# A change to a kernel

A Trainium2 kernel in raw Bass. Each change is traced through the code before it is run; then its result is given, and at the end why.

## The inputs

From the reference program:

~~~python
kernel_name = 'mk_adj_ffn_d1_adj_r2_e4d03a'
~~~

The reference program's inputs, by name, type and shape:

~~~text
x: float32 [16, 512, 256]
adj: float32 [16, 512, 512]
L0_gnn_W1: float32 [512, 256]
L0_gnn_b1: float32 [512]
L0_gnn_gamma: float32 [512]
L0_gnn_beta: float32 [512]
L0_gnn_W2: float32 [256, 512]
L0_gnn_b2: float32 [256]
L0_ffn_weight: float32 [256, 256]
~~~

## The kernel

This version passes the check below. Parts that the changes do not touch are left out, as marked.

~~~python
import concourse.bass as bass
from concourse import mybir
from concourse.alu_op_type import AluOpType as ALU
from contextlib import ExitStack
def adjacency_gnn_then_fp8_ffn(nc, x, adj, W1, b1, gamma, beta, W2, b2, ffn_w, out):
    FP32, FP16, BF16, U32 = mybir.dt.float32, mybir.dt.float16, mybir.dt.bfloat16, mybir.dt.uint32
    ACT = mybir.ActivationFunctionType
    AX = mybir.AxisListType
    ALL_REDUCE_MAX = bass.bass_isa.ReduceOp.max
    PART = 128
    G, C, D = x.shape
    F = W1.shape[0]
    TILES = C // PART
    DT = D // PART
    FT = F // PART
    assert (TILES, DT, FT) == (4, 2, 4) and G % 2 == 0 and G >= 6 and W2.shape == (D, F) and ffn_w.shape == (D, D)
    PAIRS = TILES // 2
    EPS = 1e-5
    FP8_MAX = 448.0
    AMAX_FLOOR = 1e-12
    SMALLEST = 1.2e-38
    M_SCALE = 64.0
    Z_DOWN = 1.0 / 16.0
    Z_SCALE = M_SCALE * Z_DOWN
    W_SCALE = 256.0
# ... lines 26 to 31 stand in the diff
    U_STRIDE = D + 2
    x_dram = x.rearrange("g (p k) d -> g p k d", k=TILES)
    adj_dram = adj.rearrange("g (p k) e -> g p k e", k=TILES)
    out_dram = out.rearrange("g (p k) d -> g p k d", k=TILES)
    edge_w_dram = adj[:, 0, :]
    with ExitStack() as ctx:
        def sb(name, shape, dt):
            return ctx.enter_context(nc.sbuf_tensor(name, shape, dt))
        rows = sb("rows", [PART, 240], FP32)
        taken = [0]
        def small(*shape):
            size = 1
            for s in shape:
                size *= s
            at, taken[0] = taken[0], taken[0] + size
            part = rows[:, at:at + size]
            return part if len(shape) == 1 else part.rearrange("p (a b) -> p a b", b=shape[1])
        def sem(name):
            return ctx.enter_context(nc.semaphore(name))
        x1 = sb("x1", [PART, G, TILES, D], FP32)
        v = sb("v", [PART, G, TILES, D], FP32)
        w1_hi = sb("w1_hi", [PART, DT, F], FP16)
        w1_lo = sb("w1_lo", [PART, DT, F], FP16)
        w2_hi = sb("w2_hi", [PART, FT, D], FP16)
        w2_lo = sb("w2_lo", [PART, FT, D], FP16)
        wq = sb("wq", [PART, DT, D], BF16)
        b1_all = sb("b1_all", [PART, F], FP32)
        b2_all = sb("b2_all", [PART, D], FP32)
        gamma_col = sb("gamma_col", [PART, FT], FP32)
        beta_col = sb("beta_col", [PART, FT], FP32)
        ident = sb("ident", [PART, PART], FP32)
        ident16 = sb("ident16", [PART, PART], FP16)
        ident_bf = sb("ident_bf", [PART, PART], BF16)
        bias_row = sb("bias_row", [PART, PAIRS, D], FP16)
# ... lines 66 to 68 left out
        adj_in = sb("adj_in", [PART, TILES, C], FP32)
# ... lines 70 to 100 left out
        dinv = small(TILES)
        dinv1 = small(TILES)
        dinv2 = [small(TILES) for p in range(2)]
# ... lines 104 to 115 left out
        v_amax = small(G)
        w_amax = small(4)
        w_amax_all = small(4)
        w_safe = small(4)
        w_pow2 = small(4)
        w_inv = small(4)
# ... lines 122 to 127 stand in the diff
        w2_raw = setup[:, 1024:2048].rearrange("p (k f) -> p k f", k=DT)
# ... lines 129 to 145 stand in the diff
        q_nat = [HT[p][:, 0:2, :].rearrange("p a b -> p (a b)").bitcast(BF16) for p in range(2)]
        qT = [HT[p][:, 2:4, :].bitcast(BF16) for p in range(2)]
        bank = [ctx.enter_context(nc.psum_tensor(f"bank{i}", [PART, 512], FP32)) for i in range(8)]
        p_banks = [bank[0], bank[1], bank[2], bank[0]]
        p2_banks = [bank[1], bank[2], bank[0], bank[1]]
        o_banks = [bank[2], bank[0], bank[1], bank[2]]
# ... lines 152 to 157 left out
        y_banks = [[bank[0], bank[1]], [bank[2], bank[3]]]
        qT_banks = [bank[6], bank[7]]
        x_in, adj_fetched = sem("x_in"), sem("adj_fetched")
        w1_in, w2_in, ffn_in, edge_in, vec_in = sem("w1_in"), sem("w2_in"), sem("ffn_in"), sem("edge_in"), sem("vec_in")
        ident_zero, ident_done, consts_done, ident16_done = sem("ident_zero"), sem("ident_done"), sem("consts_done"), sem("ident16_done")
        edge_rows_zero, edge_rows_T, setup_vec = sem("edge_rows_zero"), sem("edge_rows_T"), sem("setup_vec")
# ... lines 164 to 173 stand in the diff
        H_done, HT_psum, HT_done, edge_w_copied = sem("H_done"), sem("HT_psum"), sem("HT_done"), sem("edge_w_copied")
        p_psum, binv_done, m_hi_done, m_lo_done = sem("p_psum"), sem("binv_done"), sem("m_hi_done"), sem("m_lo_done")
        z_psum, z_hi_done, z_lo_done = sem("z_psum"), sem("z_hi_done"), sem("z_lo_done")
        d_psum, dve_chain = sem("d_psum"), sem("dve_chain")
        a_psum, a_done, relu_done, mean_done, sq_done = sem("a_psum"), sem("a_done"), sem("relu_done"), sem("mean_done"), sem("sq_done")
        h_var_done, h_rstd_done, h_shift_done = sem("h_var_done"), sem("h_rstd_done"), sem("h_shift_done")
# ... lines 180 to 190 left out
        def wait(eng, semaphore, count):
            if isinstance(count, int) and count <= 0:
                return
            eng.wait_ge(semaphore, count)
# ... lines 195 to 202 left out
        def run_ffn_steps(eng, step):
            for n in range(2):
                step(n, n % 2, n)
            with eng.Fori(2, G - 3, 2) as n:
                step(n, 0, None)
# ... lines 208 to 214 stand in the diff
        def _(sp):
            sp.dma_start(x1[:, 0, :, :], x_dram[0]).then_inc(x_in, 16)
# ... lines 217 to 226 stand in the diff
            with sp.Fori(0, G) as g:
                sp.wait_ge(y_done, (g + 1) * PAIRS)
                sp.dma_start(out_dram[bass.ds(g, 1)].rearrange("g p k d -> p g k d"), x1[:, bass.ds(g, 1), :, :]).then_inc(out_stored, 16)
            sp.wait_ge(out_stored, 16 * G)
        @block.gpsimd
        def _(pool):
# ... lines 233 to 238 left out
            nc.gpsimd.memset(one_by_f[:, :], 1.0 / F).then_inc(consts_done, 1)
            nc.gpsimd.memset(u_hi[:, :, D:U_STRIDE], 1.0).then_inc(consts_done, 1)
            nc.gpsimd.memset(bias_lhs[:, :], X_SCALE).then_inc(consts_done, 1)
            pool.wait_ge(consts_done, 5)
            def x_inverse_std(g):
                pool.wait_ge(x_moments, g + 1)
# ... lines 245 to 254 stand in the diff
                base = x1[:, bass.ds(g, 1), :, :].rearrange("p g k d -> p (g k) d")
                nc.gpsimd.tensor_tensor(base, base, u[:, :, :], ALU.add).then_inc(base_done, 1)
            def fetch_edge_w(g):
                wait(pool, d_psum, g)
                nc.gpsimd.tensor_copy(edge_w_now[:, :, :], edge_w[:, :, bass.ds(g, 1), :].rearrange("p k g c -> p (k g) c")).then_inc(edge_w_copied, 1)
# ... lines 260 to 272 left out
            def v_inverse_std(g):
                pool.wait_ge(v_moments, g + 1)
                nc.gpsimd.tensor_tensor(v_var[:, :], v_mv[:, :, 1], eps_col[:, :], ALU.add).then_inc(v_var_done, 1)
                nc.gpsimd.tensor_scalar(v_neg_mean[:, :], v_mv[:, :, 0], -1.0, 0.0, ALU.mult, ALU.add).then_inc(v_var_done, 1)
                pool.wait_ge(v_var_done, 2 * (g + 1))
                nc.gpsimd.tensor_tensor(v_rstd[:, :], v_var[:, :], minus_half[:, :], ALU.pow).then_inc(v_rstd_done, 1)
# ... lines 279 to 297 stand in the diff
            pool.wait_ge(row_amax_done, 1)
            nc.gpsimd.partition_all_reduce(ffn_scale[:, 1:2], ffn_scale[:, 0:1], PART, ALL_REDUCE_MAX).then_inc(all_amax_done, 1)
            def ffn_step(n, par, at):
                if live(at, 0):
                    pool.wait_ge(q_sum_done, n + 1)
                    wait(pool, qT_psum, n - 1)
# ... lines 304 to 306 left out
        def _(act):
# ... lines 308 to 310 left out
            act.dma_start(b2_all[:, :], b2.partition_broadcast(PART)).then_inc(vec_in, 16)
            with nc.allow_non_contiguous_dma(reason="two short vectors, once"):
                act.dma_start(gamma_col[:, :], gamma.rearrange("(k p) -> p k", p=PART)).then_inc(vec_in, 16)
                act.dma_start(beta_col[:, :], beta.rearrange("(k p) -> p k", p=PART)).then_inc(vec_in, 16)
            def u_high(g):
                act.wait_ge(u_done, TILES * (g + 1))
# ... lines 317 to 330 stand in the diff
                            nc.scalar.activation(m_hi[:, j, :], p_banks[j][:, 0:D], ACT.Copy, scale=binv64[:, j:j + 1]).then_inc(m_hi_done, 1)
# ... lines 332 to 341 stand in the diff
                        nc.scalar.activation(v[:, bass.ds(n - 2, 1), t, :].rearrange("p g d -> p (g d)"), x1[:, bass.ds(n - 2, 1), t, :].rearrange("p g d -> p (g d)"), ACT.Identity,
                                             bias=v_shift[:, t:t + 1], scale=v_rstd[:, t:t + 1]).then_inc(v_done, 1)
                if live(at, -1):
                    act.wait_ge(xw_psum, PAIRS * (n - 1) + 1)
                    nc.scalar.activation(xw_hi[:, 0:2, :].rearrange("p a d -> p (a d)"), x_banks[0][:, :], ACT.Copy, scale=X_DOWN).then_inc(xw_hi_done, 1)
# ... lines 347 to 371 left out
            def magnitude(g, par, first):
                if not first:
                    act.wait_ge(q_rounder_done, g - 1)
                nc.scalar.activation(q_abs[par], v[:, bass.ds(g, 1), :, :].rearrange("p g k d -> p (g k d)"), ACT.Abs,
                                     scale=ffn_scale[:, 4:5]).then_inc(q_abs_done, 1)
# ... lines 377 to 388 left out
        def _(dve):
            chain = [0]
            def link(ins, k=1):
                chain[0] += k
                ins.then_inc(setup_vec, 1)
                dve.wait_ge(setup_vec, chain[0])
# ... lines 395 to 400 left out
            def x_statistics(g):
                dve.wait_ge(x_in, 16 * (g + 1))
                nc.vector.memset(dve_gate[:, 0:1], 0.0)
                for t in range(TILES):
                    nc.vector.bn_stats(x_six[:, t, :], x1[:, bass.ds(g, 1), t, :].rearrange("p g d -> p (g d)")).then_inc(x_six_done, 1)
                dve.wait_ge(x_six_done, TILES * (g + 1))
                nc.vector.memset(dve_gate[:, 1:2], 0.0)
                for t in range(TILES):
                    ins = nc.vector.bn_aggr(x_mv[:, t, :], x_six[:, t, :])
                ins.then_inc(x_moments, 1)
            def make_u(g):
                dve.wait_ge(x_rstd_done, g + 1)
                wait(dve, base_done, g)
                for t in range(TILES):
                    nc.vector.tensor_scalar(u[:, t, :], x1[:, bass.ds(g, 1), t, :].rearrange("p g d -> p (g d)"),
                                            x_mv[:, t, 0:1], x_rstd[:, t:t + 1], ALU.subtract, ALU.mult).then_inc(u_done, 1)
            def make_mask(g, par):
# ... lines 418 to 425 stand in the diff
            nc.vector.tensor_copy(edge_w[:, :, :, 0], edge_cols).then_inc(edge_w_done, 1)
            dve.wait_ge(edge_w_done, 1)
            link(nc.vector.tensor_tensor(edge_rest, edge_cols, edge_w[:, :, :, 0], ALU.subtract))
            nc.vector.tensor_copy(edge_w[:, :, :, 1], edge_rest).then_inc(edge_w_done, 1)
# ... lines 430 to 487 stand in the diff
                    nc.vector.tensor_copy(HT[par][:, 2 * j:2 * j + 2, :].rearrange("p a c -> p (a c)"),
                                          ht_banks[j][:, :].bitcast(FP16)).then_inc(HT_done, 1)
                def m_low(j):
                    dve.wait_ge(m_hi_done, TILES * n + j + 1)
                    nc.vector.scalar_tensor_tensor(m_lo[:, j, :], p_banks[j][:, 0:D], binv64[:, j:j + 1], m_hi[:, j, :],
                                                   ALU.mult, ALU.subtract).then_inc(m_lo_done, 1)
                def h_low(t):
                    dve.wait_ge(hT_hi_done, TILES * (n - 1) + t + 1)
                    nc.vector.tensor_tensor(hT_lo[:, t, :], t_banks[t][:, :], hT_hi[:, t, :], ALU.subtract).then_inc(hT_lo_done, 1)
                def invert_count(j):
                    dve.wait_ge(p_psum, TILES * n + j + 1)
# ... lines 499 to 508 stand in the diff
                if live(at, -2):
                    nc.vector.bn_stats(v_six[:, TILES - 1, :], x1[:, bass.ds(n - 2, 1), TILES - 1, :].rearrange("p g d -> p (g d)")).then_inc(v_six_done, 1)
                    dve.wait_ge(v_six_done, TILES * (n - 1))
                    nc.vector.memset(dve_gate[:, 2:3], 0.0)
# ... lines 513 to 520 stand in the diff
                        nc.vector.scalar_tensor_tensor(z_lo[:, k, :], z_banks[k][:, :], Z_DOWN, z_hi[:, k, :],
                                                       ALU.mult, ALU.subtract).then_inc(z_lo_done, 1)
                if live(at, 1):
                    make_u(n + 1)
                if live(at, 0):
                    dve.wait_ge(d_psum, n + 1)
                    nc.vector.tensor_reduce(deg[:, :], d_bank[:, 0:TILES * W_PAD].rearrange("p (k c) -> p k c", c=W_PAD), AX.X, ALU.add).then_inc(deg_steps, 1)
                    dve.wait_ge(deg_steps, 4 * n + 1)
                    nc.vector.tensor_scalar(deg_pos[:, :], deg[:, :], 0.0, None, ALU.is_gt)
                    nc.vector.tensor_scalar(deg_safe[:, :], deg[:, :], SMALLEST, None, ALU.max).then_inc(deg_steps, 1)
                    dve.wait_ge(deg_steps, 4 * n + 2)
                    nc.vector.reciprocal(deg_inv[:, :], deg_safe[:, :]).then_inc(deg_steps, 1)
# ... lines 533 to 540 stand in the diff
                        nc.vector.tensor_reduce(v_amax[:, bass.ds(n - 2, 1)], v[:, bass.ds(n - 2, 1), :, :].rearrange("p g k d -> p (g k) d"), AX.XY, ALU.max, apply_absolute_value=True).then_inc(v_amax_done, 1)
                    if live(at, -1):
                        dve.wait_ge(xw_hi_done, PAIRS * (n - 1) + q + 1)
                        nc.vector.scalar_tensor_tensor(xw_lo[:, 2 * q:2 * q + 2, :].rearrange("p a d -> p (a d)"), x_banks[q][:, :], X_DOWN,
# ... lines 545 to 552 stand in the diff
                    dve.wait_ge(relu_done, TILES * (n + 1))
                    nc.vector.tensor_scalar(h_neg_mean[:, :], h_sum[:, :], -1.0 / F, None, ALU.mult).then_inc(mean_done, 1)
                if live(at, -1):
                    for t in range(TILES):
                        dve.wait_ge(m2_hi_done, TILES * (n - 1) + t + 1)
                        nc.vector.scalar_tensor_tensor(m_lo[:, t, :], p2_banks[t][:, 0:D], binv[1 - par][:, t:t + 1], m_hi[:, t, :],
# ... lines 559 to 566 stand in the diff
                            dve.wait_ge(x1_done, TILES * (n - 1) + t)
                        dve.wait_ge(o_psum, TILES * (n - 1) + t + 1)
                        nc.vector.scalar_tensor_tensor(row[t], o_banks[t][:, 0:D], dinv2[1 - par][:, t:t + 1], row[t],
                                                       ALU.mult, ALU.add).then_inc(x1_done, 1)
                        if t >= 1:
                            nc.vector.bn_stats(v_six[:, t - 1, :], row[t - 1]).then_inc(v_six_done, 1)
# ... lines 573 to 604 left out
        def _(pe):
            pe.wait_ge(ident_done, 1)
            pe.wait_ge(edge_in, 16)
            for k in range(TILES):
                ins = nc.tensor.transpose(bank[7][:, PART * k:PART * (k + 1)], edge_rows[:, PART * k:PART * (k + 1)], ident[:, :])
            ins.then_inc(edge_rows_T, 1)
            pe.wait_ge(w1_in, 16)
            for k in range(DT):
# ... lines 613 to 639 stand in the diff
                        for e in range(2):
                            for t in range(TILES):
                                ins = nc.tensor.transpose(
                                    ht_banks[j][:, :].bitcast(FP16)[:, C * e + PART * t:C * e + PART * (t + 1)],
# ... lines 644 to 651 stand in the diff
                    else:
                        pe.wait_ge(m_lo_done, TILES * n + 1)
                    for k in range(TILES):
                        nc.tensor.matmul(p_banks[j][:, 0:D + 1], mask[:, k, PART * j:PART * (j + 1)], u_hi[:, k, 0:D + 1],
                                         start=(k == 0), stop=False)
                        ins = nc.tensor.matmul(p_banks[j][:, 0:D], mask[:, k, PART * j:PART * (j + 1)], u_lo[:, k, :],
                                               start=False, stop=(k == TILES - 1))
                    ins.then_inc(p_psum, 1)
                def transpose_h(t):
                    pe.wait_ge((h_done, h_done_pool)[t // 2], 2 * (n - 1) + t % 2 + 1)
                    if t == 3:
                        pe.wait_ge(hT_lo_done, TILES * (n - 1) + 1)
# ... lines 664 to 670 stand in the diff
                        if not is_m and live(at, -1):
                            transpose_h(j)
                if live(at, 0):
# ... lines 674 to 680 stand in the diff
                            if d == 0:
                                pe.wait_ge(m_lo_done, TILES * n + k + 1)
                                if k == 2:
                                    pe.wait_ge(HT_done, 2 * (n + 1))
                            nc.tensor.matmul(z_banks[d][:, :], m_hi[:, k, PART * d:PART * (d + 1)], maskT[:, k, :], start=(k == 0), stop=False)
                            ins = nc.tensor.matmul(z_banks[d][:, :], m_lo[:, k, PART * d:PART * (d + 1)], maskT[:, k, :],
                                                   start=False, stop=(k == TILES - 1))
                        ins.then_inc(z_psum, 1)
                    pe.wait_ge(edge_w_copied, n + 1)
                    for t in range(TILES):
                        for k in range(TILES):
# ... lines 692 to 697 stand in the diff
                        pe.wait_ge(weights_done, DT + 1)
                    pe.wait_ge(hT_lo_done, TILES * n)
                    for q in range(PAIRS):
                        if q == 1 and live(at, 0):
                            pe.wait_ge(z_lo_done, DT * n + 1)
                        nc.tensor.matmul(x_banks[q][:, :], bias_lhs[:, :], bias_row[:, :, :].rearrange("p a d -> p (a d)"), start=True, stop=False)
                        for tt in range(2):
                            t = 2 * q + tt
                            for k in range(FT):
# ... lines 707 to 709 left out
                                nc.tensor.matmul(dst, hi, w2_lo[:, k, :], start=False, stop=False)
                                ins = nc.tensor.matmul(dst, lo, w2_hi[:, k, :], start=False, stop=(tt == 1 and k == FT - 1))
                        ins.then_inc(xw_psum, 1)
                if live(at, 0):
                    if at == 0:
# ... lines 715 to 720 stand in the diff
                            pe.wait_ge(a_done, TILES * n + 1)
                        for k in range(DT):
                            hi, lo = z_hi[:, k, PART * t:PART * (t + 1)], z_lo[:, k, PART * t:PART * (t + 1)]
                            nc.tensor.matmul(a_banks[t][:, :], hi, w1_hi[:, k, :], start=(k == 0), stop=False)
                            nc.tensor.matmul(a_banks[t][:, :], hi, w1_lo[:, k, :], start=False, stop=False)
                            ins = nc.tensor.matmul(a_banks[t][:, :], lo, w1_hi[:, k, :], start=False, stop=(k == DT - 1))
                        ins.then_inc(a_psum, 1)
                if live(at, -1):
                    pe.wait_ge(xw_lo_done, PAIRS * n)
                    for j in range(TILES):
# ... lines 731 to 737 left out
                        for k in range(TILES):
                            nc.tensor.matmul(p2_banks[j][:, 0:D], old_mask[:, k, PART * j:PART * (j + 1)], xw_hi[:, k, :], start=(k == 0), stop=False)
                            ins = nc.tensor.matmul(p2_banks[j][:, 0:D], old_mask[:, k, PART * j:PART * (j + 1)], xw_lo[:, k, :],
                                                   start=False, stop=(k == TILES - 1))
                        ins.then_inc(p2_psum, 1)
                if live(at, -1):
                    for k in range(TILES):
                        pe.wait_ge(m2_lo_done, TILES * (n - 1) + max(k, 1) + 1)
                        for t in (range(1) if k < 2 else range(2)):
                            for kk in (range(3) if (t, k) == (1, 2) else (k,)):
                                nc.tensor.matmul(o_banks[t][:, 0:D], old_maskT[:, kk, PART * t:PART * (t + 1)], m_hi[:, kk, :], start=(kk == 0), stop=False)
                                ins = nc.tensor.matmul(o_banks[t][:, 0:D], old_maskT[:, kk, PART * t:PART * (t + 1)], m_lo[:, kk, :],
# ... lines 750 to 752 left out
                    for t in (2, 3):
                        if t == 3:
                            pe.wait_ge(x1_done, TILES * (n - 1) + 1)
                        for k in range(TILES):
                            nc.tensor.matmul(o_banks[t][:, 0:D], old_maskT[:, k, PART * t:PART * (t + 1)], m_hi[:, k, :], start=(k == 0), stop=False)
                            ins = nc.tensor.matmul(o_banks[t][:, 0:D], old_maskT[:, k, PART * t:PART * (t + 1)], m_lo[:, k, :],
# ... lines 759 to 799 left out
~~~

## The check

Each version is built for the chip and then run in the instruction-level simulator with its race detector on. The run must end, and the outputs must be finite and agree with the reference within bounds. A version can fail by a data race, a semaphore race, a deadlock, NaN or inf, wrong values, a read of memory that it has not written, or a refusal by the build. The simulator fills memory that was never written with NaN and refuses most reads of bytes that still belong to an earlier tile. The race detector takes semaphore waits and drains, with what follows from them, as order. Queue order serves between TensorE's matmuls and transposes, except in the row-tile case below; on another engine it does not order a compute instruction's write after an earlier compute instruction's read, whatever the distance. It also counts as data races, when nothing orders them, two engines on one PSUM bank and 32-partition quadrant, reads included; two matmuls from different row tiles of one tiling mode into one bank and quadrant; and two Pool instructions in which different Q7 cores both read or both write the same 16 partitions, the cores being counted from each operand's start partition. A wait on an engine's compute instruction covers its earlier compute instructions. Most reads of SBUF or PSUM bytes last written under another tensor's name are refused, padding included.

## Change 1, to the kernel above

~~~diff
--- before.py
+++ after.py
@@ -26,6 +26,7 @@
     X_DOWN = 1.0 / 16.0
     X_SCALE = W_SCALE * X_DOWN
     EXPONENT = 0x7F800000
+    WEIGHT_FLOOR = 1e-30
     ROUND_FLOOR = 1.5 * 2.0 ** -6
     ROUND_SCALE = float(2 ** 20 - 1)
     W_PAD = 4
@@ -122,6 +123,7 @@
         w_mul = small(4)
         dinv_mul = small(2)
         bias_mul = small(1)
+        bias_col = small(DT)
         ffn_scale = small(8)
         setup = v[:, G - 8:G, :, :].rearrange("p g k d -> p (g k d)")
         w1_raw = setup[:, 0:1024].rearrange("p (k d) -> p k d", k=FT)
@@ -129,17 +131,15 @@
         w1T_raw = setup[:, 2048:3072].rearrange("p (k f) -> p k f", k=DT)
         w2T_raw = setup[:, 3072:4096].rearrange("p (k d) -> p k d", k=FT)
         w2g_raw = setup[:, 4096:5120].rearrange("p (k d) -> p k d", k=FT)
-        ffn_raw = setup[:, 5120:5632].rearrange("p (k d) -> p k d", k=DT)
-        edge_rows = setup[:, 5632:6144]
-        edge_cols = setup[:, 6144:6208].rearrange("p (k g) -> p k g", k=TILES)
-        edge_rest = setup[:, 6208:6272].rearrange("p (k g) -> p k g", k=TILES)
-        edge_rest2 = setup[:, 6272:6336].rearrange("p (k g) -> p k g", k=TILES)
-        bias_f = setup[:, 6336:6592]
-        bias_lo_f = setup[:, 6592:6720].bitcast(FP16)
-        bias_hi_f = setup[:, 6720:6848].bitcast(FP16)
-        wq_in = setup[:, 7168:7680]
-        wq_rounder = setup[:, 7680:8192]
-        wq_sum = setup[:, 0:512]
+        edge_rows = setup[:, 5120:5632]
+        edge_cols = setup[:, 5632:5696].rearrange("p (k g) -> p k g", k=TILES)
+        edge_rest = setup[:, 5696:5760].rearrange("p (k g) -> p k g", k=TILES)
+        edge_rest2 = setup[:, 5760:5824].rearrange("p (k g) -> p k g", k=TILES)
+        bias_f = setup[:, 6144:6400]
+        bias_lo_f = setup[:, 6400:6528].bitcast(FP16)
+        bias_hi_f = setup[:, 6528:6656].bitcast(FP16)
+        ffn_raw = setup[:, 7168:7680]
+        wq_in, wq_rounder, wq_sum = adj_in[:, 0, :], adj_in[:, 1, :], adj_in[:, 2, :]
         q_abs = [h[:, 2 * p:2 * p + 2, :].rearrange("p a b -> p (a b)") for p in range(2)]
         q_sum = [adj_in[:, 2 * p:2 * p + 2, :].rearrange("p a b -> p (a b)") for p in range(2)]
         q_rounder = [H[p][:, :, :].rearrange("p a b -> p (a b)").bitcast(FP32) for p in range(2)]
@@ -164,10 +164,11 @@
         w1_T, w2_T, bias_T = sem("w1_T"), sem("w2_T"), sem("bias_T")
         w1T_copied, w2T_copied = sem("w1T_copied"), sem("w2T_copied")
         amax_rows, amax_all, scales_done = sem("amax_rows"), sem("amax_all"), sem("scales_done")
+        w2g_done, bias_col_psum, bias_col_done, bias_out = sem("w2g_done"), sem("bias_col_psum"), sem("bias_col_done"), sem("bias_out")
         w1_hi_done, w2_hi_done, weights_done, edge_w_done, bias_done = (
             sem("w1_hi_done"), sem("w2_hi_done"), sem("weights_done"), sem("edge_w_done"), sem("bias_done"))
-        x_six_done, v_six_done, deg_steps, dinv_done, fc2_done = (
-            sem("x_six_done"), sem("v_six_done"), sem("deg_steps"), sem("dinv_done"), sem("fc2_done"))
+        x_six_done, v_six_done, deg_steps, dinv1_done, dinv2_done = (
+            sem("x_six_done"), sem("v_six_done"), sem("deg_steps"), sem("dinv1_done"), sem("dinv2_done"))
         x_moments, x_rstd_done, x_var_done, u_done, u_hi_done, u_lo_done, base_half, base_done = (
             sem("x_moments"), sem("x_rstd_done"), sem("x_var_done"), sem("u_done"), sem("u_hi_done"),
             sem("u_lo_done"), sem("base_half"), sem("base_done"))
@@ -208,7 +209,10 @@
                 step(n + 1, 1, None)
             for n in range(G - 2, G + 2):
                 step(n, n % 2, n)
-        FIRST_ORDER = ((True, (0, 1, 2)), (False, (0, 1, 2)), (True, (3,)), (False, (3,)))
+        def first_order(at):
+            if at == 1:
+                return ((True, (0, 1, 2, 3)), (False, (0, 1, 2, 3)))
+            return ((True, (0, 1, 2)), (False, (0, 1, 2)), (True, (3,)), (False, (3,)))
         def live(at, g_ahead):
             return at is None or 0 <= at + g_ahead < G
         @block.sync
@@ -217,10 +221,10 @@
             sp.dma_start(adj_in[:, :, :], adj_dram[0]).then_inc(adj_fetched, 16)
             sp.dma_start(w1_raw, W1.rearrange("(k p) d -> p k d", p=PART)).then_inc(w1_in, 16)
             sp.dma_start(w2_raw, W2.rearrange("(k p) f -> p k f", p=PART)).then_inc(w2_in, 16)
-            sp.dma_start(ffn_raw, ffn_w.rearrange("(k p) d -> p k d", p=PART)).then_inc(ffn_in, 16)
+            sp.dma_start(ffn_raw.rearrange("p (k d) -> p k d", k=DT), ffn_w.rearrange("(k p) d -> p k d", p=PART)).then_inc(ffn_in, 16)
             def fetch(g):
+                sp.dma_start(x1[:, bass.ds(g, 1), :, :], x_dram[bass.ds(g, 1)].rearrange("g p k d -> p g k d")).then_inc(x_in, 16)
                 wait(sp, H_done, g)
-                sp.dma_start(x1[:, bass.ds(g, 1), :, :], x_dram[bass.ds(g, 1)].rearrange("g p k d -> p g k d")).then_inc(x_in, 16)
                 sp.dma_start(adj_in[:, :, :], adj_dram[bass.ds(g, 1)].rearrange("g p k e -> p (g k) e")).then_inc(adj_fetched, 16)
             with sp.Fori(1, G) as g:
                 fetch(g)
@@ -245,10 +249,11 @@
                 nc.gpsimd.tensor_tensor(x_var[:, :], x_mv[:, :, 1], eps_col[:, :], ALU.add).then_inc(x_var_done, 1)
                 pool.wait_ge(x_var_done, g + 1)
                 nc.gpsimd.tensor_tensor(x_rstd[:, :], x_var[:, :], minus_half[:, :], ALU.pow).then_inc(x_rstd_done, 1)
-            def u_low_and_base(g):
+            def u_low(g):
                 pool.wait_ge(u_hi_done, g + 1)
                 wait(pool, p_psum, TILES * g)
                 nc.gpsimd.tensor_tensor(u_lo[:, :, :], u[:, :, :], u_hi[:, :, 0:D], ALU.subtract).then_inc(u_lo_done, 1)
+            def make_base(g):
                 nc.gpsimd.tensor_tensor(u[:, :, :], u[:, :, :], b2_all[:, :].unsqueeze(1).to_broadcast([PART, TILES, D]), ALU.add).then_inc(base_half, 1)
                 pool.wait_ge(base_half, g + 1)
                 nc.gpsimd.tensor_tensor(pool_gate[:, :], eps_col[:, :], eps_col[:, :], ALU.add)
@@ -279,19 +284,32 @@
                 pool.wait_ge(v_rstd_done, g + 1)
                 nc.gpsimd.tensor_tensor(v_shift[:, :], v_neg_mean[:, :], v_rstd[:, :], ALU.mult).then_inc(v_shift_done, 1)
             x_inverse_std(0)
-            pool.wait_ge(vec_in, 64)
-            u_low_and_base(0)
-            pool.wait_ge(amax_rows, 4)
-            nc.gpsimd.partition_all_reduce(w_amax_all[:, :], w_amax[:, :], PART, ALL_REDUCE_MAX).then_inc(amax_all, 1)
+            u_low(0)
+            pool.wait_ge(amax_rows, 1)
+            nc.gpsimd.partition_all_reduce(w_amax_all[:, 0:1], w_amax[:, 0:1], PART, ALL_REDUCE_MAX).then_inc(amax_all, 1)
             pool.wait_ge(edge_w_done, 3)
             fetch_edge_w(0)
+            x_inverse_std(1)
+            pool.wait_ge(vec_in, 64)
+            make_base(0)
             def step(n, par, at):
                 if live(at, 1):
-                    x_inverse_std(n + 1)
-                    u_low_and_base(n + 1)
+                    if at != 0:
+                        x_inverse_std(n + 1)
+                    u_low(n + 1)
+                    if at != 0:
+                        make_base(n + 1)
                     fetch_edge_w(n + 1)
+                if at == 0:
+                    pool.wait_ge(w2T_copied, PAIRS)
+                    nc.gpsimd.tensor_tensor(w2g_raw, w2T_raw, gamma_col[:, :].unsqueeze(2).to_broadcast([PART, FT, D]),
+                                            ALU.mult).then_inc(w2g_done, 1)
                 if live(at, 0):
                     normalise_h(n)
+                if at == 0:
+                    pool.wait_ge(amax_rows, 4)
+                    nc.gpsimd.partition_all_reduce(w_amax_all[:, 1:4], w_amax[:, 1:4], PART, ALL_REDUCE_MAX).then_inc(amax_all, 1)
+                    make_base(1)
                 if live(at, -1):
                     v_inverse_std(n - 1)
             run_steps(pool, step)
@@ -317,14 +335,11 @@
                 wait(act, p_psum, TILES * g)
                 nc.scalar.activation(u_hi[:, :, 0:D], u[:, :, :], ACT.Copy).then_inc(u_hi_done, 1)
             u_high(0)
-            act.wait_ge(scales_done, 1)
-            act.wait_ge(w1T_copied, DT)
             for k in range(DT):
-                nc.scalar.activation(w1_hi[:, k, :], w1T_raw[:, k, :], ACT.Copy, scale=w_mul[:, 0:1]).then_inc(w1_hi_done, 1)
-            act.wait_ge(w2T_copied, 2 * PAIRS)
-            nc.scalar.activation(w2_hi[:, :, :], w2g_raw, ACT.Copy, scale=w_mul[:, 1:2]).then_inc(w2_hi_done, 1)
+                act.wait_ge(w1_T, k + 1)
+                nc.scalar.activation(w1T_raw[:, k, :], bank[3 + k][:, :], ACT.Copy).then_inc(w1T_copied, 1)
             def step(n, par, at):
-                for is_m, tiles in FIRST_ORDER:
+                for is_m, tiles in first_order(at):
                     for j in tiles:
                         if is_m and live(at, 0):
                             act.wait_ge(binv_done, TILES * n + j + 1)
@@ -332,10 +347,21 @@
                         if not is_m and live(at, -1):
                             act.wait_ge(hT_psum, TILES * (n - 1) + j + 1)
                             nc.scalar.activation(hT_hi[:, j, :], t_banks[j][:, :], ACT.Copy).then_inc(hT_hi_done, 1)
+                if at == 0:
+                    act.wait_ge(scales_done, 1)
+                    for k in range(DT):
+                        nc.scalar.activation(w1_hi[:, k, :], w1T_raw[:, k, :], ACT.Copy, scale=w_mul[:, 0:1]).then_inc(w1_hi_done, 1)
+                if at == 1:
+                    act.wait_ge(scales_done, 2)
+                    nc.scalar.activation(w2_hi[:, :, :], w2g_raw, ACT.Copy, scale=w_mul[:, 1:2]).then_inc(w2_hi_done, 1)
                 if live(at, 0):
                     for k in range(DT):
                         act.wait_ge(z_psum, DT * n + k + 1)
                         nc.scalar.activation(z_hi[:, k, :], z_banks[k][:, :], ACT.Copy, scale=Z_DOWN).then_inc(z_hi_done, 1)
+                if at == 0:
+                    for q in range(PAIRS):
+                        act.wait_ge(w2_T, q + 1)
+                        nc.scalar.activation(w2T_raw[:, 2 * q:2 * q + 2, :].rearrange("p k d -> p (k d)"), bank[1 + q][:, :], ACT.Copy).then_inc(w2T_copied, 1)
                 if live(at, -2):
                     act.wait_ge(v_shift_done, n - 1)
                     for t in range(TILES):
@@ -418,8 +444,8 @@
                 dve.wait_ge(adj_fetched, 16 * (g + 1))
                 nc.vector.tensor_scalar(H[par][:, :, :], adj_in[:, :, :], 0.0, None, ALU.not_equal).then_inc(H_done, 1)
             x_statistics(0)
+            make_u(0)
             make_mask(0, 0)
-            make_u(0)
             dve.wait_ge(edge_rows_T, 1)
             edge_psum = bank[7][:, :].rearrange("p (k c) -> p k c", k=TILES)[:, :, 0:G]
             link(nc.vector.tensor_copy(edge_cols, edge_psum))
@@ -430,58 +456,49 @@
             dve.wait_ge(edge_w_done, 2)
             link(nc.vector.tensor_tensor(edge_rest2, edge_rest, edge_w[:, :, :, 1], ALU.subtract))
             nc.vector.tensor_copy(edge_w[:, :, :, 2], edge_rest2).then_inc(edge_w_done, 1)
-            dve.wait_ge(vec_in, 64)
-            for k in range(DT):
-                dve.wait_ge(w1_T, k + 1)
-                nc.vector.tensor_copy(w1T_raw[:, k, :], bank[3 + k][:, :]).then_inc(w1T_copied, 1)
-            for q in range(PAIRS):
-                dve.wait_ge(w2_T, q + 1)
-                pair = [bank[5], bank[2]][q][:, :].rearrange("p (k d) -> p k d", k=2)
-                nc.vector.tensor_copy(w2T_raw[:, 2 * q:2 * q + 2, :], pair).then_inc(w2T_copied, 1)
-                for k in range(2):
-                    ins = nc.vector.tensor_scalar(w2g_raw[:, 2 * q + k, :], pair[:, k, :], gamma_col[:, 2 * q + k:2 * q + k + 1], None, ALU.mult)
-                ins.then_inc(w2T_copied, 1)
+            dve.wait_ge(w1_in, 16)
             nc.vector.tensor_reduce(w_amax[:, 0:1], w1_raw, AX.XY, ALU.max, apply_absolute_value=True).then_inc(amax_rows, 1)
-            dve.wait_ge(w2T_copied, 2 * PAIRS)
-            nc.vector.tensor_reduce(w_amax[:, 1:2], w2g_raw, AX.XY, ALU.max, apply_absolute_value=True).then_inc(amax_rows, 1)
-            dve.wait_ge(ffn_in, 16)
-            nc.vector.tensor_reduce(w_amax[:, 2:3], ffn_raw, AX.XY, ALU.max, apply_absolute_value=True).then_inc(amax_rows, 1)
-            dve.wait_ge(bias_T, 1)
-            link(nc.vector.tensor_copy(bias_f, bank[1][:, 0:D]))
-            link(nc.vector.tensor_reduce(w_amax[:, 3:4], bias_f, AX.X, ALU.max, apply_absolute_value=True))
-            nc.vector.tensor_scalar(w_amax[:, 3:4], w_amax[:, 3:4], 1.0 / F, None, ALU.mult).then_inc(amax_rows, 1)
-            dve.wait_ge(amax_all, 1)
-            link(nc.vector.tensor_scalar(w_safe[:, :], w_amax_all[:, :], 1e-30, None, ALU.max))
-            link(nc.vector.tensor_tensor(w_safe[:, 1:2], w_safe[:, 1:2], w_safe[:, 3:4], ALU.max))
-            link(nc.vector.tensor_scalar(w_pow2[:, :].bitcast(U32), w_safe[:, :].bitcast(U32), EXPONENT, None, ALU.bitwise_and))
-            link(nc.vector.reciprocal(w_inv[:, :], w_pow2[:, :]))
-            link(nc.vector.tensor_scalar(w_mul[:, :], w_inv[:, :], W_SCALE, None, ALU.mult))
-            link(nc.vector.tensor_scalar(dinv_mul[:, 0:1], w_pow2[:, 0:1], 1.0 / (Z_SCALE * W_SCALE), None, ALU.mult))
-            link(nc.vector.tensor_scalar(dinv_mul[:, 1:2], w_pow2[:, 1:2], 1.0 / X_SCALE, None, ALU.mult))
-            nc.vector.tensor_scalar(bias_mul[:, :], w_inv[:, 1:2], X_SCALE, None, ALU.mult).then_inc(scales_done, 1)
-            dve.wait_ge(scales_done, 1)
-            for k in range(DT):
-                dve.wait_ge(w1_hi_done, k + 1)
-                nc.vector.scalar_tensor_tensor(w1_lo[:, k, :], w1T_raw[:, k, :], w_mul[:, 0:1], w1_hi[:, k, :],
-                                               ALU.mult, ALU.subtract).then_inc(weights_done, 1)
-            dve.wait_ge(w2_hi_done, 1)
-            nc.vector.scalar_tensor_tensor(w2_lo[:, :, :], w2g_raw, w_mul[:, 1:2], w2_hi[:, :, :],
-                                           ALU.mult, ALU.subtract).then_inc(weights_done, 1)
-            link(nc.vector.tensor_scalar(bias_f, bias_f, bias_mul[:, :], None, ALU.mult))
-            link(nc.vector.tensor_copy(bias_hi_f, bias_f))
-            link(nc.vector.tensor_tensor(bias_lo_f, bias_f, bias_hi_f, ALU.subtract))
-            for q in range(PAIRS):
-                nc.vector.tensor_copy(bias_row[0:1, q, :], bias_hi_f[0:1, :]).then_inc(bias_done, 1)
-                nc.vector.tensor_copy(bias_row[32:33, q, :], bias_lo_f[32:33, :]).then_inc(bias_done, 1)
-            link(nc.vector.tensor_scalar(w_safe[:, 2:3], w_amax_all[:, 2:3], AMAX_FLOOR, None, ALU.max))
-            link(nc.vector.reciprocal(w_inv[:, 2:3], w_safe[:, 2:3]))
-            link(nc.vector.tensor_scalar(w_mul[:, 2:3], w_inv[:, 2:3], FP8_MAX, None, ALU.mult))
-            link(nc.vector.reciprocal(ffn_scale[:, 6:7], w_mul[:, 2:3]))
-            link(nc.vector.tensor_scalar(wq_in, ffn_raw.rearrange("p k d -> p (k d)"), w_mul[:, 2:3], None, ALU.mult))
-            link(nc.vector.scalar_tensor_tensor(wq_rounder, wq_in, -1.0, wq_in, ALU.mult, ALU.max))
-            link(nc.vector.tensor_scalar(wq_rounder, wq_rounder, ROUND_FLOOR, ROUND_SCALE, ALU.max, ALU.mult))
-            link(nc.vector.tensor_tensor(wq_sum, wq_in, wq_rounder, ALU.add))
-            link(nc.vector.tensor_tensor(wq[:, :, :].rearrange("p k d -> p (k d)"), wq_sum, wq_rounder, ALU.subtract))
+            x_statistics(1)
+            def scale_w1():
+                dve.wait_ge(amax_all, 1)
+                link(nc.vector.tensor_scalar(w_safe[:, 0:1], w_amax_all[:, 0:1], WEIGHT_FLOOR, None, ALU.max))
+                link(nc.vector.tensor_scalar(w_pow2[:, 0:1].bitcast(U32), w_safe[:, 0:1].bitcast(U32), EXPONENT, None, ALU.bitwise_and))
+                link(nc.vector.reciprocal(w_inv[:, 0:1], w_pow2[:, 0:1]))
+                nc.vector.tensor_scalar(w_mul[:, 0:1], w_inv[:, 0:1], W_SCALE, None, ALU.mult).then_inc(scales_done, 1)
+                link(nc.vector.tensor_scalar(dinv_mul[:, 0:1], w_pow2[:, 0:1], 1.0 / (Z_SCALE * W_SCALE), None, ALU.mult))
+            def magnitudes():
+                dve.wait_ge(w2g_done, 1)
+                nc.vector.tensor_reduce(w_amax[:, 1:2], w2g_raw, AX.XY, ALU.max, apply_absolute_value=True).then_inc(amax_rows, 1)
+                dve.wait_ge(ffn_in, 16)
+                nc.vector.tensor_reduce(w_amax[:, 3:4], ffn_raw, AX.X, ALU.max, apply_absolute_value=True).then_inc(amax_rows, 1)
+                link(nc.vector.tensor_reduce(w_amax[:, 2:3], bias_col[:, :], AX.X, ALU.max, apply_absolute_value=True))
+                nc.vector.tensor_scalar(w_amax[:, 2:3], w_amax[:, 2:3], 1.0 / F, None, ALU.mult).then_inc(amax_rows, 1)
+            def scale_w2():
+                dve.wait_ge(amax_all, 2)
+                link(nc.vector.tensor_tensor(w_safe[:, 1:2], w_amax_all[:, 1:2], w_amax_all[:, 2:3], ALU.max))
+                link(nc.vector.tensor_scalar(w_safe[:, 1:2], w_safe[:, 1:2], WEIGHT_FLOOR, None, ALU.max))
+                link(nc.vector.tensor_scalar(w_pow2[:, 1:2].bitcast(U32), w_safe[:, 1:2].bitcast(U32), EXPONENT, None, ALU.bitwise_and))
+                link(nc.vector.reciprocal(w_inv[:, 1:2], w_pow2[:, 1:2]))
+                nc.vector.tensor_scalar(w_mul[:, 1:2], w_inv[:, 1:2], W_SCALE, None, ALU.mult).then_inc(scales_done, 1)
+                nc.vector.tensor_scalar(bias_mul[:, :], w_inv[:, 1:2], X_SCALE, None, ALU.mult)
+                link(nc.vector.tensor_scalar(dinv_mul[:, 1:2], w_pow2[:, 1:2], 1.0 / X_SCALE, None, ALU.mult))
+                nc.vector.tensor_scalar(dinv2[0][:, :], dinv[:, :], dinv_mul[:, 1:2], None, ALU.mult).then_inc(dinv2_done, 1)
+                link(nc.vector.tensor_scalar(bias_f, bias_f, bias_mul[:, :], None, ALU.mult))
+                link(nc.vector.tensor_copy(bias_hi_f, bias_f))
+                link(nc.vector.tensor_tensor(bias_lo_f, bias_f, bias_hi_f, ALU.subtract))
+                for q in range(PAIRS):
+                    nc.vector.tensor_copy(bias_row[0:1, q, :], bias_hi_f[0:1, :]).then_inc(bias_done, 1)
+                    nc.vector.tensor_copy(bias_row[32:33, q, :], bias_lo_f[32:33, :]).then_inc(bias_done, 1)
+            def round_ffn_weight():
+                link(nc.vector.tensor_scalar(w_safe[:, 3:4], w_amax_all[:, 3:4], AMAX_FLOOR, None, ALU.max))
+                link(nc.vector.reciprocal(w_inv[:, 3:4], w_safe[:, 3:4]))
+                link(nc.vector.tensor_scalar(w_mul[:, 3:4], w_inv[:, 3:4], FP8_MAX, None, ALU.mult))
+                link(nc.vector.reciprocal(ffn_scale[:, 6:7], w_mul[:, 3:4]))
+                link(nc.vector.tensor_scalar(wq_in, ffn_raw, w_mul[:, 3:4], None, ALU.mult))
+                link(nc.vector.scalar_tensor_tensor(wq_rounder, wq_in, -1.0, wq_in, ALU.mult, ALU.max))
+                link(nc.vector.tensor_scalar(wq_rounder, wq_rounder, ROUND_FLOOR, ROUND_SCALE, ALU.max, ALU.mult))
+                link(nc.vector.tensor_tensor(wq_sum, wq_in, wq_rounder, ALU.add))
+                link(nc.vector.tensor_tensor(wq[:, :, :].rearrange("p k d -> p (k d)"), wq_sum, wq_rounder, ALU.subtract))
             def step(n, par, at):
                 def maskT_out(j):
                     dve.wait_ge(HT_psum, 2 * n + j + 1)
@@ -499,10 +516,24 @@
                     nc.vector.tensor_scalar(count64[:, j:j + 1], p_banks[j][:, D:D + 1], 1.0, 1.0 / M_SCALE, ALU.max, ALU.mult).then_inc(dve_chain, 1)
                     dve.wait_ge(dve_chain, 5 * n + j + 1)
                     nc.vector.reciprocal(binv64[:, j:j + 1], count64[:, j:j + 1]).then_inc(binv_done, 1)
-                for work, j in ((maskT_out, 0), (invert_count, 0), (invert_count, 1), (m_low, 0), (invert_count, 2), (m_low, 1), (m_low, 2),
-                                (h_low, 0), (h_low, 1), (invert_count, 3), (maskT_out, 1), (m_low, 3), (h_low, 2), (h_low, 3)):
+                m_before_h = ((maskT_out, 0), (invert_count, 0), (invert_count, 1), (m_low, 0), (invert_count, 2), (m_low, 1), (m_low, 2))
+                h_before_m = ((h_low, 0), (h_low, 1))
+                m_last = ((invert_count, 3), (maskT_out, 1), (m_low, 3))
+                h_last = ((h_low, 2), (h_low, 3))
+                order = m_before_h + m_last + h_before_m + h_last if at == 1 else m_before_h + h_before_m + m_last + h_last
+                for work, j in order:
+                    if at == 1 and (work, j) == (h_low, 0):
+                        scale_w2()
                     if live(at, -1 if work is h_low else 0):
                         work(j)
+                if at == 0:
+                    scale_w1()
+                if at == 1:
+                    dve.wait_ge(w2_hi_done, 1)
+                    nc.vector.scalar_tensor_tensor(w2_lo[:, :, :], w2g_raw, w_mul[:, 1:2], w2_hi[:, :, :],
+                                                   ALU.mult, ALU.subtract).then_inc(weights_done, 1)
+                if at == G:
+                    round_ffn_weight()
                 if live(at, 0):
                     dve.wait_ge(binv_done, TILES * (n + 1))
                     nc.vector.tensor_scalar(binv[par][:, :], binv64[:, :], 1.0 / M_SCALE, None, ALU.mult).then_inc(dve_chain, 1)
@@ -513,8 +544,13 @@
                     for t in range(TILES):
                         ins = nc.vector.bn_aggr(v_mv[:, t, :], v_six[:, t, :])
                     ins.then_inc(v_moments, 1)
-                if live(at, 1):
+                if live(at, 1) and at != 0:
                     x_statistics(n + 1)
+                if at == 0:
+                    for k in range(DT):
+                        dve.wait_ge(w1_hi_done, k + 1)
+                        nc.vector.scalar_tensor_tensor(w1_lo[:, k, :], w1T_raw[:, k, :], w_mul[:, 0:1], w1_hi[:, k, :],
+                                                       ALU.mult, ALU.subtract).then_inc(weights_done, 1)
                 if live(at, 0):
                     for k in range(DT):
                         dve.wait_ge(z_hi_done, DT * n + k + 1)
@@ -533,8 +569,9 @@
                     dve.wait_ge(deg_steps, 4 * n + 3)
                     nc.vector.tensor_tensor(dinv[:, :], deg_inv[:, :], deg_pos[:, :], ALU.mult).then_inc(deg_steps, 1)
                     dve.wait_ge(deg_steps, 4 * n + 4)
-                    nc.vector.tensor_scalar(dinv1[:, :], dinv[:, :], dinv_mul[:, 0:1], None, ALU.mult).then_inc(dinv_done, 1)
-                    nc.vector.tensor_scalar(dinv2[par][:, :], dinv[:, :], dinv_mul[:, 1:2], None, ALU.mult).then_inc(dinv_done, 1)
+                    nc.vector.tensor_scalar(dinv1[:, :], dinv[:, :], dinv_mul[:, 0:1], None, ALU.mult).then_inc(dinv1_done, 1)
+                    if at != 0:
+                        nc.vector.tensor_scalar(dinv2[par][:, :], dinv[:, :], dinv_mul[:, 1:2], None, ALU.mult).then_inc(dinv2_done, 1)
                 for q in range(PAIRS):
                     if q == 1 and live(at, -2):
                         dve.wait_ge(v_done, TILES * (n - 1))
@@ -545,8 +582,13 @@
                                                        xw_hi[:, 2 * q:2 * q + 2, :].rearrange("p a d -> p (a d)"),
                                                        ALU.mult, ALU.subtract).then_inc(xw_lo_done, 1)
                 if live(at, 0):
-                    dve.wait_ge(dinv_done, 2 * (n + 1))
+                    dve.wait_ge(dinv1_done, n + 1)
+                    if at == 0:
+                        dve.wait_ge(vec_in, 64)
                     for t in range(TILES):
+                        if at == 0 and t == 2:
+                            dve.wait_ge(bias_col_psum, 1)
+                            nc.vector.tensor_copy(bias_col[:, :], bank[0][:, 0:DT]).then_inc(bias_col_done, 1)
                         dve.wait_ge(a_psum, TILES * n + t + 1)
                         nc.vector.scalar_tensor_tensor(h[:, t, :], a_banks[t][:, :], dinv1[:, t:t + 1], b1_all[:, :],
                                                        ALU.mult, ALU.add).then_inc(a_done, 1)
@@ -559,8 +601,13 @@
                                                        ALU.mult, ALU.subtract).then_inc(m2_lo_done, 1)
                 if live(at, 1):
                     make_mask(n + 1, 1 - par)
+                if at == 0:
+                    dve.wait_ge(bias_T, 1)
+                    nc.vector.tensor_copy(bias_f, bank[0][:, D:2 * D]).then_inc(bias_out, 1)
+                    magnitudes()
                 if live(at, -1):
                     dve.wait_ge(base_done, n)
+                    dve.wait_ge(dinv2_done, n)
                     row = [x1[:, bass.ds(n - 1, 1), t, :].rearrange("p g d -> p (g d)") for t in range(TILES)]
                     for t in range(TILES):
                         if t >= 1:
@@ -613,27 +660,13 @@
                 for f in range(FT):
                     ins = nc.tensor.transpose(bank[3 + k][:, PART * f:PART * (f + 1)], w1_raw[:, f, PART * k:PART * (k + 1)], ident[:, :])
                 ins.then_inc(w1_T, 1)
-            pe.wait_ge(w2_in, 16)
-            for q in range(PAIRS):
-                for kk in range(2):
-                    for o in range(DT):
-                        f = 2 * q + kk
-                        ins = nc.tensor.transpose([bank[5], bank[2]][q][:, D * kk + PART * o:D * kk + PART * (o + 1)],
-                                                  w2_raw[:, o, PART * f:PART * (f + 1)], ident[:, :])
-                ins.then_inc(w2_T, 1)
-            pe.wait_ge(vec_in, 64)
-            pe.wait_ge(w2T_copied, 2 * PAIRS)
-            for f in range(FT):
-                ins = nc.tensor.matmul(bank[1][:, 0:D], beta_col[:, f:f + 1].to_broadcast([PART, PART]), w2T_raw[:, f, :],
-                                       start=(f == 0), stop=(f == FT - 1))
-            ins.then_inc(bias_T, 1)
             pe.wait_ge(ident16_done, 2)
             pe.wait_ge(consts_done, 5)
             def step(n, par, at):
                 mask, maskT, old_mask, old_maskT = H[par], HT[par], H[1 - par], HT[1 - par]
                 if live(at, 0):
                     pe.wait_ge(H_done, n + 1)
-                    wait(pe, dinv_done, 2 * n)
+                    wait(pe, deg_steps, 4 * n - 3)
                     if at == 0:
                         pe.wait_ge(edge_w_done, 3)
                     for j in range(2):
@@ -644,8 +677,8 @@
                                     mask[:, t, PART * (2 * j + e):PART * (2 * j + e + 1)], ident16[:, :])
                         ins.then_inc(HT_psum, 1)
                     pe.wait_ge(u_lo_done, n + 1)
-                    if at == 0:
-                        pe.wait_ge(amax_rows, 4)
+                    if at == 1:
+                        pe.wait_ge(bias_out, 1)
                 def edge_sums(j):
                     if j < 3:
                         wait(pe, x1_done, TILES * (n - 2) + j + 2)
@@ -664,7 +697,7 @@
                     for k in range(FT):
                         ins = nc.tensor.transpose(t_banks[t][:, PART * k:PART * (k + 1)], h[:, t, PART * k:PART * (k + 1)], ident[:, :])
                     ins.then_inc(hT_psum, 1)
-                for is_m, tiles in FIRST_ORDER:
+                for is_m, tiles in first_order(at):
                     for j in tiles:
                         if is_m and live(at, 0):
                             edge_sums(j)
@@ -674,7 +707,6 @@
                     pe.wait_ge(HT_done, 2 * n + 1)
                     if at == 0:
                         pe.wait_ge(w1T_copied, DT)
-                        pe.wait_ge(w2T_copied, 2 * PAIRS)
                     for d in range(DT):
                         wait(pe, hT_lo_done, TILES * (n - 1) + 2 + d)
                         for k in range(TILES):
@@ -692,6 +724,16 @@
                             ins = nc.tensor.matmul(d_bank[:, W_PAD * t:W_PAD * (t + 1)], maskT[:, k, PART * t:PART * (t + 1)],
                                                    edge_w_now[:, k, :], start=(k == 0), stop=(k == TILES - 1))
                     ins.then_inc(d_psum, 1)
+                if at == 0:
+                    pe.wait_ge(w2_in, 16)
+                    for q in range(PAIRS):
+                        pe.wait_ge(m_lo_done, q + 2)
+                        for kk in range(2):
+                            for o in range(DT):
+                                f = 2 * q + kk
+                                ins = nc.tensor.transpose(bank[1 + q][:, D * kk + PART * o:D * kk + PART * (o + 1)],
+                                                          w2_raw[:, o, PART * f:PART * (f + 1)], ident[:, :])
+                        ins.then_inc(w2_T, 1)
                 if live(at, -1):
                     if at == 1:
                         pe.wait_ge(bias_done, 2 * PAIRS)
@@ -715,6 +757,21 @@
                         pe.wait_ge(weights_done, DT)
                     pe.wait_ge(z_lo_done, DT * (n + 1))
                     for t in range(TILES):
+                        if at == 0 and t == 2:
+                            pe.wait_ge(vec_in, 64)
+                            pe.wait_ge(w2T_copied, PAIRS)
+                            pe.wait_ge(m_lo_done, TILES)
+                            for o in range(DT):
+                                for f in range(FT):
+                                    ins = nc.tensor.matmul(bank[0][:, o:o + 1], w2T_raw[:, f, PART * o:PART * (o + 1)], beta_col[:, f:f + 1],
+                                                           start=(f == 0), stop=(f == FT - 1))
+                            ins.then_inc(bias_col_psum, 1)
+                        if at == 0 and t == 3:
+                            pe.wait_ge(bias_col_done, 1)
+                            for o in range(DT):
+                                ins = nc.tensor.matmul(bank[0][:, D + PART * o:D + PART * (o + 1)], bias_col[:, o:o + 1].to_broadcast([PART, PART]),
+                                                       ident[:, :], start=True, stop=True)
+                            ins.then_inc(bias_T, 1)
                         if t in (1, 2):
                             wait(pe, xw_lo_done, PAIRS * (n - 1) + t)
                         if t == 3:
~~~

### Trace

1. Inventory, in diff order.
   - Constants and smalls: `WEIGHT_FLOOR` is added. `bias_col = small(DT)` adds 2 columns of `rows`.
   - Setup views in `v[:, G-8:G]` move. `ffn_raw` goes to 7168:7680, and `wq_in/wq_rounder/wq_sum` go to `adj_in` rows 0 to 2.
   - Semaphores: `w2g_done`, `bias_col_psum`, `bias_col_done`, `bias_out`. `dinv_done` splits into `dinv1_done` and `dinv2_done`.
   - `first_order(at)` gives all m tiles first at step 1.
   - SP: in `fetch(g)` the x load moves above `wait(sp, H_done, g)`.
   - Pool: `u_low` and `make_base` are split, there are two all-reduces, and w2g is made on Pool.
   - ACT: copies w1T and w2T out of PSUM. `w1_hi` is made at step 0 and `w2_hi` at step 1.
   - DVE: `make_u(0)` precedes the mask, `x_statistics(1)` joins the prelude, and `scale_w1`, `magnitudes`, `scale_w2` and `round_ffn_weight` are spread over steps 0, 1 and G.
   - PE: w2 transposes go to banks 1 and 2, and the bias matmuls to bank 0, in step 0.

2. Setup views. `edge_cols` has 64 columns for 4 tiles, so G = 16 and setup covers graphs 8 to 15. `ffn_raw` lies in graph 15. It is read at step 16 by `round_ffn_weight`, whose operations are all linked. ACT writes `v` graph 15 at step 17 behind `v_shift_done` 16, which needs `v_moments` 16, issued by DVE at step 17. That closes it. `bias_*` lies in graph 14 and is last read at step 1. `adj_in` was last read by `make_mask(15)` at step 14, with DVE waits since. The total of `rows` cannot be formed from the printed lines; growth is 2 columns.

3. SP loads. Before: `wait(sp, H_done, g)`, then the x load. `H_done` g comes from `make_mask(g-1)`, which DVE issued after `x_statistics(g-1)` had waited `x_in` 16*g. So x load g started only once the wait for load g-1 had passed, and each `x_in` threshold had one possible source.

4. After: `sp.dma_start(x1[:, 0...]).then_inc(x_in, 16)`, then adj, w1, w2 and ffn, then for g=1 at once `sp.dma_start(x1[:, bass.ds(g, 1)...]).then_inc(x_in, 16)`, and only then `wait(sp, H_done, g)`. SP has no wait between x loads 0 and 1. DVE meanwhile does `dve.wait_ge(x_in, 16 * (g + 1))`, which is 16 for g=0. Can load 1 help meet 16? Both increment `x_in` and both can be in flight.

5. Does queue order answer this? The Trainium skill (DMA: Bandwidth & Descriptors) says that each DMA's 16 comes from up to 16 engines finishing independently, that completion is not FIFO per issuing engine, and that two DMAs in flight on one semaphore let a wait pass early with stale partitions. It asks for one semaphore per in-flight slot. Nothing here orders the increments of load 1 after the wait for 16.

6. Middle trips. Load 2 follows `H_done` 1. DVE now issues `make_mask(0)` before `x_statistics(1)`, whose wait is 32, so load 2 can be in flight while 32 is awaited. For g=9, load 9 follows `H_done` 8, which is `make_mask(7)` at the end of step 6; the wait for load 8 (144) comes at step 7. The overlap repeats to load 15. `adj_fetched` keeps its gate. `vec_in` is shared by four loads but is awaited only at the total 64, which closes it.

7. `x_statistics(1)` in the prelude. Does bn_aggr(1) overwrite `x_mv` under readers? The Pool reader of graph 0 is covered by `x_rstd_done` 1 in `make_u(0)`; `make_u(0)` itself is covered by the wait on `x_six_done` 8. Pool rewrites `x_rstd` only after `x_moments` 2. Closed.

8. ACT `w1_hi` reads `w1T_raw`, which ACT wrote. It waits `scales_done` 1, issued by DVE after `m_hi_done` 4, and that ACT work is later than the copies. `w2g_raw` on Pool waits `w2T_copied` 2 and `vec_in` 64. `amax_rows` reaches 1 in the prelude and 4 in `magnitudes`. `scales_done` reaches 1, then 2.

9. Banks. w2 transposes at q=0 and q=1 wait `m_lo_done` 2 and 3, so banks 1 and 2 are free. Bank 0 waits `m_lo_done` 4. DVE copies `bias_col` after `bias_col_psum`, and PE rewrites bank 0 only after `bias_col_done`. The later read of `bias_col` by DVE is behind `bias_T`, which follows `bias_col_done`. At step 1 the p matmuls wait `bias_out` 1, and `w2T_copied` 2 was already awaited. The two bias_col groups are sequential, so the second start clears bits only. The values hold: column o holds bias of block o, and broadcast against `ident` gives the row. The assignments of `a_banks` and `z_banks` are left out.

10. Deadlock at step 0. PE t=2 needs `w2T_copied`, which ACT gives after z_hi. z_hi needs z, and z needs `w1T_copied` 2 from the ACT prelude. Pool waits `amax_rows` 4 after `normalise_h(0)`. DVE reaches `magnitudes` after `make_mask(1)`, needing only `w2g_done`, issued earlier on Pool. Step 1: `scale_w2` waits `amax_all` 2, already on its way, and PE, ACT and DVE all put m before h. No cycle is found.

11. `dinv2_done`: `scale_w2` gives 1, steps 1 to 15 give 2 to 16, and waits run from 1 to 16. `deg_steps` 4n-3 is the reduce that read `d_bank`, so the replaced PE wait still holds.

12. Weighing. Scaling, banks, views and waits close on the printed lines. The moved x load does not: from graph 0 on, an `x_in` threshold can be met by increments of two unordered DMAs. A data race on `x1` would follow from it, but the ambiguous wait comes first. The uncertainty is whether the detector takes same-queue DMA increments as ordered. The forecast is a semaphore race on `x_in`.

Verdict before the run: it fails with a semaphore race (chance of passing: 27 in 100).

### Result

The version failed with a semaphore race.

~~~text
SemaphoreRace: DVE (I-952) waits for semaphore $100 x_in >= 16, which can be met by SP (I-52) (incremented it to 16) and also by SP (I-72) (incremented it to 32): on hardware the wait may pass after either.
~~~

## Trying a fix

Steps 4 and 5 found it: DVE (I-952) awaits `x_in` >= 16, which SP (I-52), load 0, or SP (I-72), load 1, can meet. Step 6 extends this to later loads. Waiting for `x_moments` g orders load g after the preceding `x_in` wait, yet before the mask.

~~~diff
--- before.py
+++ after.py
@@ -224,4 +224,5 @@
             sp.dma_start(ffn_raw.rearrange("p (k d) -> p k d", k=DT), ffn_w.rearrange("(k p) d -> p k d", p=PART)).then_inc(ffn_in, 16)
             def fetch(g):
+                wait(sp, x_moments, g)
                 sp.dma_start(x1[:, bass.ds(g, 1), :, :], x_dram[bass.ds(g, 1)].rearrange("g p k d -> p g k d")).then_inc(x_in, 16)
                 wait(sp, H_done, g)
~~~

`x_moments` g comes from `x_statistics(g - 1)`, behind its `x_in` wait for 16*g, so only one uncounted load can be outstanding. DVE always raises `x_moments` g before `H_done` g, which SP awaits anyway, so no new cycle arises. The x load stays ahead of the mask wait and no space is added. A second fault in the moved setup work, or in the bank assignments left out, remains the main risk. Chance of passing: 77 in 100.

The patched version passed the check.

The pass confirms that `wait(sp, x_moments, g)` cures the fault; it was not run on a chip. Load g now follows DVE's wait for `16 * g`, and still precedes SP's wait for `H_done` g. The patch gives up the overlap of load g with load g-1, and also holds load g for the statistics of graph g-1. Two semaphores, by parity of g, might keep that overlap, but no run tested them.

## Why change 1 failed

Before the change, load g followed `H_done` g, which `make_mask(g-1)` gives after `x_statistics(g-1)` has waited for 16·g.

The deciding rule is in the message and in the Trainium skill's page on DMA: up to 16 engines finish independently, so early increments of a later DMA can fill the count of an earlier one.

A chip could be harmed: by that page, the wait can pass before all of graph 0 has landed, and `bn_stats` could then read stale bytes of `x1`. It was not run on a chip.

The trace in hindsight. Steps 4 and 5 decided it, and both hold. The counts in steps 3, 6 and 11 recount correctly, including 144 for the load of graph 8.

Step 10 is false in "needing only `w2g_done`". Before `magnitudes()` DVE also runs `dve.wait_ge(bias_T, 1)`, and inside it `dve.wait_ge(ffn_in, 16)`. `bias_T` comes from PE after `bias_col_done`, which DVE issued earlier, so no cycle follows.

The result settles step 12's doubt: the detector does not take increments of two DMAs on SP's queue as ordered. Step 9 left `a_banks` and `z_banks` open; the patched version shows no checker fault there. The `x1` data race of step 12 was not reported, and the patch removes its cause too.

To carry over. When a DMA is moved above a wait in a prefetch loop, check whether that wait was what kept two DMAs on one counting semaphore from being in flight together while a consumer waits for the lower count.
